# A change to a kernel

A Trainium2 kernel in Tile. Each change is traced through the code before it is run; then its result is given, and at the end why.

## The inputs

From the reference program:

~~~python
kernel_name = 'mk_conv_seq_d2_conv_nchw384_70bf76'
~~~

The reference program's inputs, by name, type and shape:

~~~text
x: float32 [8, 384, 32, 32]
L0_conv_w_qkv: float32 [1152, 384]
L0_conv_b_qkv: float32 [1152]
L0_conv_w_proj: float32 [384, 384]
L0_conv_b_proj: float32 [384]
L0_conv_g1: float32 [384]
L0_conv_beta1: float32 [384]
L0_conv_g2: float32 [384]
L0_conv_beta2: float32 [384]
L0_conv_w_fc1: float32 [1536, 384]
L0_conv_b_fc1: float32 [1536]
L0_conv_w_fc2: float32 [384, 1536]
L0_conv_b_fc2: float32 [384]
L1_conv_dw_w: float32 [384, 1, 7, 7]
L1_conv_dw_b: float32 [384]
L1_conv_ln_w: float32 [384]
L1_conv_ln_b: float32 [384]
L1_conv_w1: float32 [384, 1536]
L1_conv_b1: float32 [1536]
L1_conv_grn_gamma: float32 [1536]
L1_conv_grn_beta: float32 [1536]
L1_conv_w2: float32 [1536, 384]
L1_conv_b2: float32 [384]
~~~

## The kernel

This version passes the check below. Parts that the changes do not touch are left out, as marked.

~~~python
import heapq
from contextlib import ExitStack
import concourse.bass as bass
import concourse.tile as tile
from concourse import mybir
from concourse._compat import with_exitstack
from concourse.masks import make_identity
F32 = mybir.dt.float32
AF = mybir.ActivationFunctionType
ALU = mybir.AluOpType
AX = mybir.AxisListType
P = 128
B, C, H, W = 8, 384, 32, 32
N = H * W
CT = C // P
HEADS, HD = 8, 48
NP = HEADS // 2
HID = 4 * C
HT = HID // P
KS, PAD = 7, 3
HP, WP = H + 2 * PAD, W + 2 * PAD
NH = N // 2
KT = N // P
VW = HD + 1
CM = 2
NC = HT // CM
U = 0.857
SCALE = HD ** -0.5
EPS0, EPS1, GRN_EPS = 1e-5, 1e-6, 1e-6
SUM_LOW, SUM_HIGH = 1e-25, 1e25
FORMS = (
# ... lines 32 to 47 left out
ORDER = (0, NP - 1, 1, 2)
DENSE = []
# ... lines 50 to 52 left out
_WIDTHS = [
# ... lines 54 to 61 left out
NVEC = _n
class Flow:
    def __init__(self):
        self.now, self.n, self.due, self.inside = 0.0, 0, [], False
    def pe(self, us):
        self.now += us
        if self.inside:
            return
        self.inside = True
        while self.due and self.due[0][0] <= self.now:
            at, _, chain, paced = heapq.heappop(self.due)
            self._step(chain, at, paced)
        self.inside = False
    def _step(self, chain, at, paced):
        wait = next(chain, None)
        if wait is not None:
            self.n += 1
            heapq.heappush(self.due, ((at if paced else self.now) + wait, self.n, chain, paced))
    def spawn(self, chain, paced=False):
        self._step(chain, self.now, paced)
        return chain
    def finish(self, chain):
        if chain is None:
            return
        self.due = [d for d in self.due if d[2] is not chain]
        heapq.heapify(self.due)
        inside, self.inside = self.inside, True
        for _ in chain:
            pass
        self.inside = inside
# ... lines 92 to 105 left out
):
    nc = tc.nc
    PSUM = bass.MemoryType.PSUM
    const = ctx.enter_context(tc.tile_pool(name="const", bufs=1))
    one = ctx.enter_context(tc.tile_pool(name="one", bufs=1))
    two = ctx.enter_context(tc.tile_pool(name="two", bufs=2))
    three = ctx.enter_context(tc.tile_pool(name="three", bufs=3))
    ring = ctx.enter_context(tc.tile_pool(name="ring", bufs=9))
    small = ctx.enter_context(tc.tile_pool(name="small", bufs=4))
    dram = ctx.enter_context(tc.tile_pool(name="dram", bufs=4, space=bass.MemoryType.DRAM))
    ps_s = ctx.enter_context(tc.tile_pool(name="ps_s", bufs=2, space=PSUM))
    ps_o = ctx.enter_context(tc.tile_pool(name="ps_o", bufs=4, space=PSUM))
    flow = Flow()
    s_fc2 = dram.tile([P, len(FORMS), 4 * P], F32, tag="s_fc2", bufs=1, name="s_fc2")
    s_w2 = dram.tile([P, len(FORMS), 4 * P], F32, tag="s_w2", bufs=1, name="s_w2")
    s_w1 = dram.tile([P, HT // 2, 4, P], F32, tag="s_w1", bufs=1, name="s_w1")
    def half(h):
        return slice(h * NH, (h + 1) * NH)
    def image_of(t, b):
        return t[b] if isinstance(b, int) else t[bass.ds(b, 1)].rearrange("o c n -> (o c) n")
    def load_x(b, tag):
        xt = one.tile([P, CT, N], F32, tag=tag, name=f"{tag}_{b}")
        src = image_of(x, b).rearrange("(c p) n -> p c n", p=P)
        for h in range(2):
            nc.sync.dma_start(out=xt[:, :, half(h)], in_=src[:, :, half(h)])
        return xt
    vec = const.tile([P, NVEC], F32, name="vec")
    wqkv = const.tile([P, 3 * CT * C], F32, name="wqkv")
    wqk_sb = wqkv[:, : 2 * CT * C].rearrange("p (c m o) -> p c m o", c=CT, o=P)
    wv_sb = wqkv[:, 2 * CT * C :].rearrange("p (c o) -> p c o", c=CT)
    wproj_sb = const.tile([P, CT, C], F32, name="wproj_sb")
    ident = const.tile([P, P], F32, name="ident")
    ones = const.tile([P, P], F32, name="ones")
    eps0 = const.tile([P, 1], F32, name="eps0")
    eps1 = const.tile([P, 1], F32, name="eps1")
    pad = const.tile([P, CT, HP, WP], F32, name="pad")
    v = const.tile([P, KT, HEADS * VW + 64 - VW], F32, name="v")
    attn = const.tile([P, NP, NH], F32, name="attn")
    low = const.tile([P, 1], F32, name="low")
    high = const.tile([P, 1], F32, name="high")
    bqk = const.tile([P, 2 * CT], F32, name="bqk")
    bv = const.tile([P, NP], F32, name="bv")
    bout = const.tile([P, CT], F32, name="bout")
    bfc1 = const.tile([P, HT], F32, name="bfc1_f")
    b1 = const.tile([P, HT], F32, name="b1_f")
    b2 = const.tile([P, CT], F32, name="b2_f")
    def col(name, i):
        at, width = VEC[name]
        assert i < width
        return vec[:, at + i : at + i + 1]
    def inner(ct):
        return pad[:, ct, PAD : PAD + H, PAD : PAD + W]
    def image(ap):
        return ap.rearrange("p (h w) -> p h w", h=H)
    def o_tile(name):
        return ps_o.tile([P, NH], F32, tag="o", name=name)
    def weighted(dst, part, name, k):
        if k == 0:
            nc.vector.tensor_scalar(dst, part, col(name, 0), None, ALU.mult)
        else:
            nc.vector.scalar_tensor_tensor(dst, part, col(name, k), dst, ALU.mult, ALU.add)
    def column_sums(ps, i, weights, rows=slice(0, P)):
        nc.tensor.matmul(out=ps[rows, i : i + 1], lhsT=weights, rhs=ones[:, 0:1], start=True, stop=True)
        flow.pe(0.2)
    def columns(name):
        at, width = VEC[name]
        return vec[:, at : at + width]
    class Weights:
        def __init__(self, plan, held=None):
            self.todo = list(plan)
            self.tiles = {}
            self.held, self.owed = held, 0
            for _ in range(9):
                self.load()
        def release(self):
            self.held = None
            owed, self.owed = self.owed, 0
            for _ in range(owed):
                self.load()
        def load(self):
            if self.todo and self.todo[0][0][0] == self.held:
                self.owed += 1
            elif self.todo:
                key, source = self.todo.pop(0)
                t = ring.tile([P, 6 * P], F32, tag="w", name="_".join(str(k) for k in key))
                if source is not None:
                    nc.sync.dma_start(out=t[:, : source.shape[1]], in_=source)
                self.tiles[key] = t.rearrange("p (k o) -> p k o", o=P)
        def at(self, *key):
            return self.tiles[key]
        def used(self, *key):
            del self.tiles[key]
            self.load()
    def chunk(w, c):
        return w[:, c * 6 * P : (c + 1) * 6 * P]
    RAW = ("A11", "A12", "A21", "A22", "A31", "A32")
    def plan_fc1(tag):
        return [((f"fc1_{tag}", c), chunk(wfc1, c)) for c in range(NC)]
    def plan_fc2(tag):
        return [((f"fc2_{tag}", a), chunk(wfc2, c)) for c, a in enumerate(RAW)]
    def block_of(w, m, k):
        at = ((m - 1) * HT + 4 * (k - 1)) * P
        return w[:, at : at + 4 * P]
    def plan_thirds(name, w, sums):
        plan = []
        for i, form in enumerate(FORMS):
            plain = form[0] == "a"
            plan.append(((name, i), block_of(w, int(form[1]), int(form[2])) if plain else sums[:, i, :]))
        return plan
    def plan_fc2_fast(tag):
        return plan_thirds(f"fc2_{tag}", wfc2, s_fc2)
    def plan_w1(tag, fast=True):
        plan = []
        for i in range(NC):
            plan.append(((f"w1_{tag}", i, "A"), chunk(w1, i)))
            if fast:
                plan.append(((f"w1_{tag}", i, "S"), s_w1[:, i, :, :].rearrange("p j o -> p (j o)")))
        return plan
    def plan_w2(tag, fast=True):
        if fast:
            return plan_thirds(f"w2_{tag}", w2, s_w2)
        return [((f"w2_{tag}", a), chunk(w2, c)) for c, a in enumerate(RAW)]
    def linear(lhsT, rhs, nk, name):
        ps = ps_s.tile([P, N], F32, tag="s", name=name)
        for k in range(nk):
            for h in range(2):
                nc.tensor.matmul(
                    out=ps[:, half(h)],
                    lhsT=lhsT(k),
# ... lines 235 to 237 left out
                )
            flow.pe(2 * U)
        return ps
    def linear_half(lhsT, rhs, nk, h, name):
        ps = o_tile(name)
        for k in range(nk):
            nc.tensor.matmul(out=ps, lhsT=lhsT(k), rhs=rhs(k)[:, half(h)], start=(k == 0), stop=(k == nk - 1))
            flow.pe(U)
        return ps
    def accumulate(bank, pairs):
        for k, (lhsT, rhs) in enumerate(pairs):
            nc.tensor.matmul(out=bank, lhsT=lhsT, rhs=rhs, start=k == 0, stop=k == len(pairs) - 1)
            flow.pe(U)
    table = [None]
    def ln_table():
        if table[0] != "ln":
            nc.scalar.preload_act_table_set("natural_log_exp_and_others")
        table[0] = "ln"
    def other_table(dst, src, function, **kw):
        nc.scalar.activation(dst, src, function, **kw)
        table[0] = None
    def layernorm(src, dst, h, eps, g, name, switch, spare=False, spaced=False, slow=1.0):
        cols = h if isinstance(h, slice) else half(h)
        if isinstance(h, slice):
            h = h.start
        width = cols.stop - cols.start
        if spare:
            a, *squares = (attn[:, i, :width] for i in range(4))
            rstd = a
        else:
            a = one.tile([P, NH], F32, tag="ln_a", name=f"{name}_a{h}")[:, :width]
        nc.vector.tensor_tensor(a, src[:, 0, cols], src[:, 1, cols], ALU.add)
        nc.vector.tensor_tensor(a, a, src[:, 2, cols], ALU.add)
        yield 2.6 * slow
        total = o_tile(f"{name}_sum{h}")[:, :width]
        nc.tensor.matmul(out=total, lhsT=ones, rhs=a, start=True, stop=True)
        flow.pe(U * width / NH)
        yield 0.8
        for ct in range(CT):
            nc.vector.scalar_tensor_tensor(dst[:, ct, cols], total, -1.0 / C, src[:, ct, cols], ALU.mult, ALU.add)
        yield 0.8 * slow
        if not spare:
            squares = [three.tile([P, NH], F32, tag="ln_sq", name=f"{name}_sq{h}_{ct}")[:, :width] for ct in range(CT)]
        for ct in range(CT):
            nc.scalar.activation(squares[ct], dst[:, ct, cols], AF.Square)
            if spaced:
                yield 1.7
        yield 0.8 if spaced else 1.8 * slow
        nc.vector.tensor_tensor(squares[0], squares[0], squares[1], ALU.add)
        nc.vector.tensor_tensor(squares[0], squares[0], squares[2], ALU.add)
        yield 1.8 * slow
        var = o_tile(f"{name}_var{h}")[:, :width]
        nc.tensor.matmul(out=var, lhsT=ones, rhs=squares[0], start=True, stop=True)
        flow.pe(U * width / NH)
        yield 0.8
        if not spare:
            rstd = one.tile([P, NH], F32, tag="ln_rstd", name=f"{name}_rstd{h}")[:, :width]
        if switch:
            ln_table()
        nc.scalar.activation(rstd, var, AF.Ln, bias=eps, scale=1.0 / C)
        nc.scalar.activation(rstd, rstd, AF.Exp, scale=-0.5)
        yield (2.6 if switch else 1.2) * slow
        for ct in range(CT):
            nc.vector.scalar_tensor_tensor(dst[:, ct, cols], dst[:, ct, cols], col(g, ct), rstd, ALU.mult, ALU.mult)
    def abreast(*args, parts=(0, 1)):
        chains = [layernorm(*args[:2], h, *args[2:], spare=(h is parts[1])) for h in parts]
        while chains:
            waits = []
            for chain in list(chains):
                wait = next(chain, None)
                if wait is None:
                    chains.remove(chain)
                else:
                    waits.append(wait)
            if waits:
                yield 1.4 * max(waits)
    def both(*args, slow=1.0):
        for h in range(2):
            yield from layernorm(*args[:2], h, *args[2:], slow=slow)
    def pieces(at):
        for i in range(2 * CT):
            own = 16 * i + (16 if i >= CT else 0)
            other = 64 * (i % 2) + HD
            yield at(NP - 1)[own : own + 16], at(i // 2)[other : other + 16]
    def qk(b, xn):
        big = one.tile([P, HT * N], F32, tag="big", name=f"qk_{b}")
        parts = big[:, : 2 * NP * N].rearrange("p (i m n) -> p i m n", i=2, m=NP)
        for m in range(CT):
            for i in range(2):
                at = i * CT + m
                def evict(dst, ps):
                    nc.scalar.activation(dst, ps, AF.Identity, bias=bqk[:, at : at + 1], scale=1.0 if i else SCALE)
                args = lambda k: wqk_sb[:, k, at, :], lambda k: xn[:, k, :], CT
                if (m, i) != (CT - 1, 1):
                    evict(parts[:, i, m, :], linear(*args, f"qk_{b}_{at}"))
        moves = [(own, other) for i in range(2) for own, other in pieces(lambda m: parts[:, i, m, :])]
        for own, other in moves[:-2]:
            nc.sync.dma_start(out=own, in_=other)
        def last_tile():
            for h in range(2):
                evict(parts[:, 1, CT - 1, half(h)], linear_half(*args, h, f"qk_{b}_last_{h}"))
            for own, other in moves[-2:]:
                nc.sync.dma_start(out=own, in_=other)
        return parts[:, 0], parts[:, 1], last_tile
    def heads(t):
        return v[:, t, : HEADS * VW].rearrange("p (h w) -> p h w", w=VW)
    def values(b, xn):
        for t in range(KT):
            ps = o_tile(f"v_{b}_{t}")
            for k in range(CT):
                nc.tensor.matmul(
                    out=ps[:, :C],
                    lhsT=xn[:, k, t * P : (t + 1) * P],
# ... lines 351 to 353 left out
                )
            flow.pe(3 * U * C / NH)
            nc.scalar.copy(heads(t)[:, :, :HD], ps[:, :C].rearrange("p (h d) -> p h d", h=HEADS))
    def proj(b, xt, qh):
        for ct in range(CT):
            ps = o_tile(f"proj_{b}_{qh}_{ct}")
            for m in range(CT):
                nc.tensor.matmul(
                    out=ps,
                    lhsT=wproj_sb[:, m, ct * P : (ct + 1) * P],
                    rhs=attn[:, m, :],
                    start=(m == 0),
                    stop=(m == CT - 1),
                )
            flow.pe(CT * U)
            nc.vector.scalar_tensor_tensor(
                xt[:, ct, half(qh)], ps, bout[:, ct : ct + 1], xt[:, ct, half(qh)], ALU.add, ALU.add
            )
    def average(b, qh, m, outs, sums, backs):
        tag = f"{b}_{qh}_{m}"
        nc.scalar.copy(attn[:, m, :], outs[0])
        yield 0.6
        nc.vector.tensor_tensor(attn[:, m, :], outs[1], attn[:, m, :], ALU.add)
        at = (qh * NP + m) * 8
        part = sums[:, at : at + 8]
        rows = attn[HD : HD + 65 : 64, m, :]
        nc.sync.dma_start(out=part, in_=rows.rearrange("j (a e) -> j a e", e=8))
        yield 2.8
        inv = small.tile([P, 8], F32, tag="inv", name=f"inv_{tag}")
        nc.vector.reciprocal(inv, part)
        back = backs[m] = dram.tile([2, NH], F32, tag=f"back{m}", name=f"back_{tag}")
# ... lines 385 to 387 left out
        while NP - 1 not in backs:
            yield 1.0
        for i, (own, other) in enumerate(pieces(lambda k: attn[:, k, :])):
            if i // 2 == m:
                nc.sync.dma_start(out=other, in_=own)
        yield 2.0
        r = two.tile([P, NH], F32, tag="r", name=f"r_{tag}")
# ... lines 395 to 400 left out
        yield 2.4
        nc.vector.tensor_tensor(attn[:, m, :], attn[:, m, :], r, ALU.mult)
    def attention(b, xt, qT, kT, last_tile, xn, first=None):
        sums = two.tile([P, 2 * NP * 8], F32, tag="sums", name=f"sums_{b}")
        outs, chains, ps, backs = {}, {}, {}, ({}, {})
        def scores(qh, m, t):
            s = ps_s.tile([P, 2, NH], F32, tag="s", name=f"s_{b}_{qh}_{m}_{t}")
            for j in range(2):
                for i in range(2):
                    k0 = t * P + 64 * i
                    nc.tensor.matmul(
                        out=s[64 * i : 64 * i + 64, j, :],
                        lhsT=kT[64 * j : 64 * j + HD, m, k0 : k0 + 64],
# ... lines 414 to 416 left out
                    )
            flow.pe(U)
            p = three.tile([P, 2, NH], F32, tag="p", name=f"p_{b}_{qh}_{m}_{t}")
            nc.scalar.activation(p, s, AF.Exp)
            return p
        def product(qh, m, t, p):
            if t == 0:
                for i in range(2):
                    outs[i] = o_tile(f"o_{b}_{qh}_{m}_{i}")
            for i in range(2):
                keys = slice(64 * i, 64 * i + 64)
                for j in range(2):
                    at = (2 * m + j) * VW
                    nc.tensor.matmul(
                        out=outs[i][64 * j : 64 * j + 64, :],
                        lhsT=v[keys, t, at : at + 64],
                        rhs=p[keys, j, :],
                        start=(t == 0),
                        stop=(t == KT - 1),
                    )
            flow.pe(U)
            if t == KT - 1:
                chains[qh, m] = flow.spawn(average(b, qh, m, dict(outs), sums, backs[qh]))
        steps = [(qh, m, t) for qh in range(2) for m in ORDER for t in range(KT)]
        ln_table()
        ln = None
        for n in range(len(steps) + 2):
            if n == 2:
                last_tile()
            if n < len(steps):
                ps[n] = scores(*steps[n])
            if n >= 2:
                product(*steps[n - 2], ps.pop(n - 2))
            if n - 2 == len(steps) // 2 + 6:
                flow.finish(first)
                for m in (NP - 1, *range(CT)):
                    flow.finish(chains[0, m])
                proj(b, xt, 0)
                ln = flow.spawn(layernorm(xt, xn, 0, eps0, "g2", f"ln2_{b}", False, spaced=True))
        def rest():
            for m in (NP - 1, *range(CT)):
                flow.finish(chains[1, m])
            for seen, op in ((low, ALU.min), (high, ALU.max)):
                ext = small.tile([P, 1], F32, tag="ext", name=f"ext_{b}_{op.name}")
                nc.vector.tensor_reduce(ext, sums, AX.X, op)
                nc.vector.tensor_tensor(seen, seen, ext, op)
            proj(b, xt, 1)
        return ln, rest
    def exact_attention(xt, qT, kT):
        nc.vector.memset(attn, 0.0)
        for qt in range(N // P):
            for m in range(NP):
                for j in range(2):
                    q0 = qt * P
                    head = 2 * m + j
                    rows = slice(64 * j, 64 * j + HD)
                    tag = f"{qt}_{head}"
                    s = ps_s.tile([P, N], F32, tag="s", name=f"xs_{tag}")
                    for h in range(2):
                        nc.tensor.matmul(
                            out=s[:, half(h)], lhsT=qT[rows, m, q0 : q0 + P], rhs=kT[rows, m, half(h)], start=True, stop=True
                        )
                    nmax = small.tile([P, 1], F32, tag="nmax", name=f"xnmax_{tag}")
                    nc.vector.tensor_reduce(nmax, s, AX.X, ALU.max, negate=True)
                    p = three.tile([P, N], F32, tag="p", name=f"xp_{tag}")
                    rsum = small.tile([P, 1], F32, tag="rsum", name=f"xrsum_{tag}")
                    nc.scalar.activation(p, s, AF.Exp, bias=nmax, accum_out=rsum)
                    nc.vector.reciprocal(rsum, rsum)
                    nc.vector.tensor_scalar(p, p, rsum, None, ALU.mult)
                    pT = three.tile([P, KT, P], F32, tag="p", name=f"xpT_{tag}")
                    for g in range(2):
                        ps = ps_o.tile([P, 4, P], F32, tag="o", name=f"xt_{tag}_{g}")
                        for i in range(4):
                            t = 4 * g + i
                            nc.tensor.transpose(ps[:, i, :], p[:, t * P : (t + 1) * P], ident)
                        nc.scalar.copy(pT[:, 4 * g : 4 * g + 4, :], ps)
                    o = o_tile(f"xo_{tag}")
                    orow = slice(64 * j, 64 * j + HD)
                    for t in range(KT):
                        nc.tensor.matmul(
                            out=o[orow, :P],
                            lhsT=v[:, t, head * VW : head * VW + HD],
# ... lines 499 to 501 left out
                        )
                    nc.vector.tensor_copy(attn[orow, m, q0 % NH : q0 % NH + P], o[orow, :P])
            if (qt + 1) * P % NH == 0:
                for own, other in pieces(lambda k: attn[:, k, :]):
                    nc.sync.dma_start(out=other, in_=own)
                proj("x", xt, qt * P // NH)
    def gelu_half(hid, m, h, xn, weights, wname, name):
        w = weights.at(wname, m // CM)[:, m % CM * CT : (m % CM + 1) * CT, :]
        ps = linear_half(lambda k: w[:, k, :], lambda k: xn[:, k, :], CT, h, f"{name}_{h}_{m}")
        other_table(hid[:, m, half(h)], ps, AF.Gelu, bias=bfc1[:, m : m + 1])
    def difference(dst, more, less):
        nc.scalar.mul(dst, less, -1.0)
        nc.gpsimd.dma_start(out=dst, in_=more, accum_op=ALU.add)
    def pad_half(xt, r, n):
        rows = slice(n * H // 2, (n + 1) * H // 2)
        nc.scalar.copy(inner(r)[:, rows, :], xt[:, r, half(n)].rearrange("p (h w) -> p h w", w=W))
    def add_first(xt, r, n, bank):
        dst = xt[:, r, half(n)]
        nc.vector.scalar_tensor_tensor(dst, bank, col("bfc2", r), dst, ALU.add, ALU.add)
    def mlp(b, xt, xn, weights, tag, ln, rest, before_fc2):
        hid = one.tile([P, HT * N], F32, tag="big", name=f"hid_{b}").rearrange("p (m n) -> p m n", m=HT)
        e = [three.tile([P, 2, NH], F32, tag="p", name=f"fc2_e_{b}_{i}") for i in range(2)]
        wa = f"fc1_{tag}"
        flow.finish(ln)
        for m in range(HT):
            gelu_half(hid, m, 0, xn, weights, wa, f"fc1_{b}")
            if m == 3 and rest:
                rest()
                ln = flow.spawn(layernorm(xt, xn, 1, eps0, "g2", f"ln2_{b}", True))
        flow.finish(ln)
        for m in range(HT):
            gelu_half(hid, m, 1, xn, weights, wa, f"fc1_{b}")
# ... lines 534 to 540 left out
        bias = lambda r: col("bfc2", r)
        by_thirds(xt, hid, e, True, weights, f"fc2_{tag}", bias, lambda r, n: pad_half(xt, r, n), f"fc2_{b}")
    def by_thirds(xt, hid, e, made, weights, wname, column, done, name):
# ... lines 544 to 547 left out
        spare = three.tile([P, 2, NH], F32, tag="p", name=f"{name}_spare")
        count = iter(range(len(FORMS)))
        def product(pairs):
            n = next(count)
            if n % 2:
                bank = ps_s.tile([P, 2, NH], F32, tag="s", name=f"{name}_p{n}")[:, 0, :]
            else:
                bank = o_tile(f"{name}_p{n}")
            w = weights.at(wname, n)
            accumulate(bank, [(w[:, k, :], pairs[k // 2][:, k % 2, :]) for k in range(4)])
            weights.used(wname, n)
            return bank
        def copy(dst, bank):
            nc.scalar.copy(dst, bank)
            return dst
        def temporary(key):
            return two.tile([P, NH], F32, tag="r", name=f"{name}_{key}")
        def bias(r, dst, part):
            nc.vector.scalar_tensor_tensor(dst, part, column(r), dst, ALU.add, ALU.add)
        def op(dst, x, y, which=ALU.add):
            nc.vector.tensor_tensor(dst, x, y, which)
        def both_pairs(dst, x, y, which=ALU.add):
            for i in range(2):
                op(dst[i], x[i], y[i], which)
                yield 1.6
        def adding(dst, src):
            for i in range(2):
                nc.gpsimd.dma_start(out=dst[i], in_=src[i], accum_op=ALU.add)
# ... lines 576 to 635 left out
    def mlp_by_halves(b, xt, xn, weights, ln, rest, between):
        hid = one.tile([P, HT * N], F32, tag="big", name=f"hid_{b}").rearrange("p (m n) -> p m n", m=HT)
# ... lines 638 to 658 left out
    def keep(b, xt):
        kept = dram.tile([C, N], F32, tag="kept", name=f"kept_{b}")
        nc.sync.dma_start(out=kept.rearrange("(c p) n -> p c n", p=P), in_=xt)
        return kept
    def convolution(acc, us, slow=0, y0=0, y1=H, ready=tuple(range(CT))):
        done = [0] * CT
        ct, n = None, 0
# ... lines 666 to 680 left out
    def block_differences(acc):
        b11, b12, b21, b22 = (acc[:, s, half(n)] for s in range(2) for n in range(2))
        t1, t2, t3, t4 = (attn[:, i, :] for i in range(4))
        yield 3.0
        for dst, one_, other in ((t1, b12, b11), (t2, b22, t1), (t3, b22, b12), (t4, b21, t2)):
            nc.vector.tensor_tensor(dst, one_, other, ALU.subtract)
            yield 1.2
    def grn_up(b, acc, weights, tag):
        y = one.tile([P, HT * N], F32, tag="big", name=f"y_{b}").rearrange("p (m n) -> p m n", m=HT)
        gx = small.tile([P, HT], F32, tag="gx", name=f"gx_{b}")
# ... lines 691 to 694 left out
        def finish(m):
            other_table(y[:, m, :], y[:, m, :], AF.Gelu, bias=b1[:, m : m + 1])
        def squares(i):
            for m in (i, i + HT // 2):
                waste = spent[i].rearrange("p a n -> p (a n)")
                nc.scalar.activation(waste, y[:, m, :], AF.Square, accum_out=gx[:, m : m + 1])
        for i in range(HT // 2):
# ... lines 702 to 705 left out
            spent[i] = ps_s.tile([P, 2, NH], F32, tag="s", name=f"h_{b}_{i}_5")
            p5 = spent[i][:, 0, :]
            c11, c12, c21, c22 = (y[:, m, half(n)] for m in (i, j) for n in range(2))
            def product(*pairs):
                bank = o_tile(f"h_{b}_{i}")
                accumulate(bank, list(pairs))
                return bank
            def plus(dst, bank, part):
                nc.vector.tensor_tensor(dst, bank, part, ALU.add)
# ... lines 715 to 733 left out
    def grn_up_straight(b, acc, weights, tag):
        y = one.tile([P, HT * N], F32, tag="big", name=f"y_{b}").rearrange("p (m n) -> p m n", m=HT)
        gx = small.tile([P, HT], F32, tag="gx", name=f"gx_{b}")
        for i in range(HT // 2):
            raw = weights.at(f"w1_{tag}", i, "A")
            for m, tiles in ((i, (0, 1, 2)), (i + HT // 2, (5, 3, 4))):
                ps = linear(lambda k: raw[:, tiles[k], :], lambda k: acc[:, k, :], CT, f"h_{b}_{m}")
                other_table(y[:, m, :], ps, AF.Gelu, bias=b1[:, m : m + 1])
                nc.scalar.activation(ps, y[:, m, :], AF.Square, accum_out=gx[:, m : m + 1])
            weights.used(f"w1_{tag}", i, "A")
        return y, gx
    def grn_down_straight(b, y, kept, weights, tag, index, todo):
        rows = [r for r, _ in todo]
        res = []
        def load():
            if len(res) < len(todo):
                r, part = todo[len(res)]
                t = three.tile([P, NH], F32, tag="res", name=f"res_{b}_{r}_{part.start}")[:, : part.stop - part.start]
                nc.sync.dma_start(out=t, in_=kept[r * P : (r + 1) * P, part])
                res.append(t)
        for _ in range(3):
            load()
        for n, (r, part) in enumerate(todo):
# ... lines 757 to 771 left out
    LAST = [slice(i * W, j * W) for i, j in ((0, 13), (13, 22), (22, 32))]
    def places():
        def flat(t):
            return t.rearrange("p c n -> p (c n)")
        na, nb = LAST[0].stop, N - LAST[0].stop
        spans_a = [(flat(one.tile([P, CT, N], F32, tag="xn", name="y_xn")), 6), (flat(v), 6)]
        spans_b = [(flat(one.tile([P, CT, N], F32, tag=tag, name=f"y_{tag}")), 5) for tag in ("x", "acc")]
        spans_b += [(flat(three.tile([P, 2, NH], F32, tag="p", name=f"y_p{i}")), 1) for i in range(2)]
        a = [t[:, i * na : (i + 1) * na] for t, n in spans_a for i in range(n)]
        b = [t[:, i * nb : (i + 1) * nb] for t, n in spans_b for i in range(n)]
        def at(k, part):
            if part.start == 0:
                return a[k]
            return b[k][:, part.start - na : part.stop - na]
        return at
    def last_up(acc, y, n, gx, weights):
        part, wa = LAST[n], f"w1_{B - 1}_{n}"
# ... lines 789 to 800 left out
    def grn_scale(b, gx, weights, tag, y=None):
# ... lines 802 to 806 left out
        mean = small.tile([P, 1], F32, tag="gmean", name=f"gmean_{b}")
# ... lines 808 to 810 left out
        scale = small.tile([P, HT], F32, tag="gscale", name=f"gscale_{b}")
# ... lines 812 to 822 left out
    row_scale = {}
    def scaled(b, w, key, spare=False):
        s = (int(key[2]) - 1) * HT // 2
        if spare:
            for k in range(HT // 2):
                nc.scalar.mul(w[:, k, :], w[:, k, :], row_scale[b][:, s + k : s + k + 1])
            return w
        factors = row_scale[b][:, s : s + HT // 2].unsqueeze(2).to_broadcast((P, HT // 2, P))
        nc.vector.tensor_tensor(w, w, factors, ALU.mult)
        return w
    def load_kept(b, kept):
        t = one.tile([P, CT, N], F32, tag="x", name=f"kept_{b}")
        nc.sync.dma_start(out=t, in_=kept.rearrange("(c p) n -> p c n", p=P))
        return t
    def grn_down(b, y, xt, weights, tag, index):
        e = [three.tile([P, 2, NH], F32, tag="p", name=f"w2_e_{b}_{i}") for i in range(2)]
        def done(r, n):
            nc.sync.dma_start(out=image_of(out, index)[r * P : (r + 1) * P, half(n)], in_=xt[:, r, half(n)])
        by_thirds(xt, y, e, False, weights, f"w2_{tag}", lambda r: b2[:, r : r + 1], done, f"o2_{b}")
    def sequence(*chains):
        for chain in chains:
            yield from chain
    def after(first, chain, us=0):
        if us:
            yield us
        while first is not None and first.gi_frame is not None:
            yield 1.0
        yield from chain
    def load_wqkv():
        nc.scalar.dma_start(out=wv_sb, in_=wv.rearrange("p (c o) -> p c o", c=CT))
        nc.scalar.dma_start(out=wqk_sb, in_=wqk.rearrange("p (c m o) -> p c m o", c=CT, o=P))
    def folds(weights):
        t = two.tile([P, NH], F32, tag="r", name="wv_beta1")[:, :C]
        for k in range(CT):
            weighted(t, wv_sb[:, k, :], "beta1", k)
        u = one.tile([P, CT, N], F32, tag="acc", name="fc1_beta2").rearrange("p c n -> p (c n)")
# ... lines 859 to 878 left out
        for ct in range(CT):
# ... lines 880 to 888 left out
    def prepare(weights):
        def blocks(name):
            t = one.tile([P, CT, N], F32, tag="acc", name=name).rearrange("p c n -> p (c n)")
            return t.rearrange("p (j k o) -> p j k o", j=4, o=P)
        def sums(t):
            a11, a21, a22, a12 = (t[:, j] for j in range(4))
            nc.vector.tensor_tensor(a22, a21, a22, ALU.add)
            nc.vector.tensor_tensor(a21, a11, a21, ALU.subtract)
            nc.vector.tensor_tensor(a11, a22, a11, ALU.subtract)
            nc.vector.tensor_tensor(a12, a12, a11, ALU.subtract)
        order = ("S2", "S3", "S1", "S4")
        def load_blocks(w, name, *which):
            t = one.tile([P, CT, N], F32, tag="acc", name=name).rearrange("p c n -> p (c n)")
            parts = []
            for j, (m, k) in enumerate(which):
                parts.append(t[:, j * 4 * P : (j + 1) * 4 * P])
                nc.gpsimd.dma_start(out=parts[j], in_=block_of(w, m, k))
            return parts
        def spare(name):
            return three.tile([P, NH], F32, tag="res", name=name)
        def sub(dst, x, y):
            nc.vector.tensor_tensor(dst, x, y, ALU.subtract)
        def add(dst, x, y):
            nc.vector.tensor_tensor(dst, x, y, ALU.add)
        def forms(name, w, store):
            def keep_form(i, t):
                nc.gpsimd.dma_start(out=store[:, i, :], in_=t)
# ... lines 916 to 935 left out
            yield 2.0
            nc.vector.tensor_scalar(a12, a12, -1.0, None, ALU.mult)
            keep_form(12, a12)
            nc.vector.tensor_scalar(a23, a23, -1.0, None, ALU.mult)
            keep_form(14, a23)
            a21, a22, a31, a32, a33, a12 = load_blocks(w, f"{name}_b", (2, 1), (2, 2), (3, 1), (3, 2), (3, 3), (1, 2))
            x, y = spare(f"{name}_v"), spare(f"{name}_w")
            nc.gpsimd.dma_start(out=x, in_=block_of(w, 2, 3))
            yield 18.0
            add(x, x, a33)
# ... lines 946 to 957 left out
            keep_form(1, a32)
        yield from forms("fc2", wfc2, s_fc2)
        weights.release()
        t = blocks("w1_sums")
        tiles = w1.rearrange("p (i a o) -> p i a o", a=6, o=P)
        for j, a in enumerate((0, 5, 3, 1)):
            nc.gpsimd.dma_start(out=t[:, j], in_=tiles[:, :, a, :])
        yield 12.0
        sums(t)
        yield 4.0
        for j, key in enumerate(order):
            nc.gpsimd.dma_start(out=s_w1[:, :, int(key[1]) - 1, :], in_=t[:, j])
        for i in range(0, HT // 2, CT):
            t = one.tile([P, CT, N], F32, tag="acc", name=f"w1_lnb_{i}").rearrange("p c n -> p (c n)")
            t = t[:, : CT * 6 * P]
            nc.gpsimd.dma_start(out=t, in_=w1[:, i * 6 * P : (i + CT) * 6 * P])
            t = t.rearrange("p (i a o) -> p i a o", a=6, o=P)
            yield 10.0
            ps = o_tile(f"b1_{i}")
            for r, order in enumerate(((0, 1, 2), (5, 3, 4))):
                dst = t[:, :, order[0], :]
                nc.vector.tensor_scalar(dst, dst, col("lnb", 0), None, ALU.mult)
                for k in (1, 2):
                    nc.vector.scalar_tensor_tensor(dst, t[:, :, order[k], :], col("lnb", k), dst, ALU.mult, ALU.add)
            yield 3.0
            for r, a in enumerate((0, 5)):
                for k in range(CT):
                    column_sums(ps, r * CT + k, t[:, k, a, :])
                m = i + r * HT // 2
                nc.vector.tensor_tensor(b1[:, m : m + CT], ps[:, r * CT : (r + 1) * CT], columns("b1")[:, m : m + CT], ALU.add)
        for r in range(CT):
            t = blocks(f"w2_gbeta_{r}")
            for s in range(2):
                nc.gpsimd.dma_start(out=t[:, s], in_=chunk(w2, 2 * r + s).rearrange("p (k o) -> p k o", o=P))
            yield 8.0
            h = HT // 2
            for s in range(2):
                g = columns("gbeta")[:, s * h : (s + 1) * h].unsqueeze(2).to_broadcast((P, h, P))
                nc.vector.tensor_tensor(t[:, s], t[:, s], g, ALU.mult)
            nc.vector.tensor_tensor(t[:, 0], t[:, 0], t[:, 1], ALU.add)
            for k in range(1, h):
                nc.vector.tensor_tensor(t[:, 0, 0, :], t[:, 0, 0, :], t[:, 0, k, :], ALU.add)
            yield 4.0
            ps = o_tile(f"b2_{r}")
            column_sums(ps, 0, t[:, 0, 0, :])
            nc.vector.tensor_tensor(b2[:, r : r + 1], ps[:, :1], col("b2", r), ALU.add)
        yield from forms("w2", w2, s_w2)
    def main():
        nc.gpsimd.memset(ones, 1.0)
        nc.gpsimd.memset(eps0, EPS0)
        nc.gpsimd.memset(eps1, EPS1)
        xn = load_x(0, "xn")
        nc.scalar.dma_start(out=vec, in_=vecs)
        load_wqkv()
        ln_table()
        flow.finish(abreast(xn, xn, eps0, "g1", "ln1_0", False))
        nc.scalar.dma_start(out=wproj_sb, in_=wproj.rearrange("p (c o) -> p c o", c=CT))
        xt = load_x(0, "x")
        for t in range(KT):
            nc.gpsimd.memset(v[:, t, :], 1.0)
        nc.gpsimd.memset(bv, 0.0)
        nc.gpsimd.memset(pad, 0.0)
        nc.gpsimd.memset(low, 1.0)
        nc.gpsimd.memset(high, 1.0)
        make_identity(nc, ident)
        plan = plan_fc1(0) + plan_fc2_fast(0)
        for b in range(1, B):
            if b < B - 1:
                plan += plan_fc1(b) + plan_fc2_fast(b)
            else:
                for h in range(2):
                    plan += plan_fc1(f"{b}_{h}") + plan_fc2(f"{b}_{h}")
            plan += plan_w1(b - 1, b < B - 1)
            if b == B - 1:
                plan += plan_w1(f"{b}_0", False)
            plan += plan_w2(b - 1, b < B - 1)
        plan += plan_w1(f"{B - 1}_1", False) + plan_w1(f"{B - 1}_2", False)
        plan += plan_w2(f"{B - 2}_b", False)[4:] + plan_w2(B - 1, False)
        weights = Weights(plan, "fc2_0")
        t = three.tile([P, 2, NH], F32, tag="p", name="wqk_beta1").rearrange("p a n -> p (a n)")[:, : 2 * C]
        for k in range(CT):
            weighted(t, wqk_sb[:, k, :, :].rearrange("p m o -> p (m o)"), "beta1", k)
        values(0, xn)
        ps = o_tile("bqk")
        for i in range(2 * CT):
            column_sums(ps, i, t[:, i * P : (i + 1) * P])
        nc.vector.tensor_tensor(bqk, ps[:, : 2 * CT], columns("bqk"), ALU.add)
        nc.vector.tensor_scalar(bqk[:, :CT], bqk[:, :CT], SCALE, None, ALU.mult)
        state = {"xn": xn, "conv": None, "acc": None, "norm1": None, "norm3": None}
        kept = {}
        def start_conv(b, us, slow=0):
            state["acc"] = one.tile([P, CT, N], F32, tag="acc", name=f"acc_{b}")
            state["conv"] = flow.spawn(convolution(state["acc"], us, slow), paced=True)
        def next_norms(b, ln=None):
            if b > 0:
                acc = state["acc"]
                flow.finish(state["conv"])
                norm = abreast(acc, acc, eps1, "lnw", f"ln3_{b - 1}", True)
                norm = sequence(norm, block_differences(acc)) if b < B - 1 else after(ln, norm)
                state["norm3"] = flow.spawn(norm)
            if b + 1 < B:
                xn = state["xn"] = load_x(b + 1, "xn")
                state["norm1"] = flow.spawn(
                    after(state["norm3"], both(xn, xn, eps0, "g1", f"ln1_{b + 1}", True, slow=1.8), 24 if b else 6)
                )
        def next_values(b):
            if b < B:
                flow.finish(state["norm1"])
                values(b, state["xn"])
        last = wqkv[:, : CT * N].rearrange("p (c n) -> p c n", c=CT)
        def last_norm(part, slow):
            return layernorm(last, last, part, eps1, "lnw", f"ln3_{B - 1}", True, slow=slow)
        ready = [], []
        def last_convolution(h, ct, ln=None):
            if ct < 0:
                next_norms(B - 1, ln)
                return
            ready[h].append(ct)
            if ct == 0:
                rows = (LAST[0].stop // W, H) if h else (0, LAST[0].stop // W)
                conv = convolution(last, 0.86 if h else 0.6, 0, *rows, ready[h])
                state["conv"] = flow.spawn(after(state["conv"], conv), paced=True)
                if h == 0:
                    state["norm_a"] = flow.spawn(after(state["conv"], last_norm(LAST[0], 2.0)))
        for b in range(B):
            qT, kT, last_tile = qk(b, state["xn"])
            if b == 0:
                folding = flow.spawn(folds(weights))
                preparing = flow.spawn(after(folding, prepare(weights)))
            xn = one.tile([P, CT, N], F32, tag="xn", name=f"xn2_{b}")
            ln2, rest = attention(b, xt, qT, kT, last_tile, xn, folding if b == 0 else None)
            if b < B - 1:
                mlp(b, xt, xn, weights, b, ln2, rest, lambda: next_norms(b))
            else:
                acc = state["acc"]
                mlp_by_halves(b, xt, xn, weights, ln2, rest, last_convolution)
            kept[b] = keep(b, xt)
            if b + 1 < B:
                acc = state["acc"]
            if b == 0:
                xt = load_x(b + 1, "x")
# ... lines 1099 to 1102 left out
            if b < B - 1:
                xt = load_kept(b - 1, kept.pop(b - 1))
            flow.finish(state["norm3"])
            if b < B - 1:
                y, gx = grn_up(b - 1, acc, weights, b - 1)
                start_conv(b, 1.46 if b == B - 2 else 1.8, 10)
                scale = flow.spawn(grn_scale(b - 1, gx, weights, b - 1, y))
                next_values(b + 1)
                flow.finish(scale)
                grn_down(b - 1, y, xt, weights, b - 1, b - 1)
                xt = load_x(b + 1, "x")
            else:
                norm_b = flow.spawn(after(state["conv"], last_norm(LAST[1], 1.0)))
                norm_c = flow.spawn(after(norm_b, last_norm(LAST[2], 1.2)))
                y, gx = grn_up_straight(b - 1, acc, weights, b - 1)
                scale = flow.spawn(grn_scale(b - 1, gx, weights, b - 1))
                flow.finish(state["norm_a"])
                sums = small.tile([P, CT, HT], F32, tag="gx_last", bufs=1, name="gx_last")
                y_last = places()
                last_up(last, y_last, 0, sums, weights)
                flow.finish(scale)
                halves = lambda k, part: y[:, k, part]
                blocks = [(r, half(n)) for r in range(CT) for n in range(2)]
                args = b - 1, halves, kept[b - 1], weights
                grn_down_straight(*args, b - 1, b - 1, blocks[:-1])
        flow.finish(state["conv"])
        flow.finish(norm_b)
        last_up(last, y_last, 1, sums, weights)
# ... lines 1131 to 1135 left out
        for i in range(1, CT):
            nc.vector.tensor_tensor(gx, gx, sums[:, i, :], ALU.add)
        scale = flow.spawn(grn_scale(B - 1, gx, weights, B - 1))
        grn_down_straight(*args, f"{B - 2}_b", B - 2, blocks[-1:])
        flow.finish(scale)
        blocks = [(r, part) for r in range(CT) for part in LAST]
        grn_down_straight(B - 1, y_last, kept[B - 1], weights, B - 1, B - 1, blocks)
    engines = {nc.tensor.engine, nc.vector.engine, nc.scalar.engine, nc.gpsimd.engine, nc.sync.engine}
    with tc.manual_schedule(engines=engines):
        main()
    def exact_path():
        load_wqkv()
        with tc.For_i(0, B) as b:
# ... lines 1149 to 1156 left out
            xn = one.tile([P, CT, N], F32, tag="xn", name="xn2_x")
# ... lines 1158 to 1161 left out
            acc = one.tile([P, CT, N], F32, tag="acc", name="acc_x")
# ... lines 1163 to 1168 left out
    fine = small.tile([P, 2], F32, tag="fine", name="fine")
# ... lines 1170 to 1174 left out
    again = small.tile([P, 1], mybir.dt.int32, tag="again", name="again")
# ... lines 1176 to 1180 left out
def _vectors(i):
    import numpy as np
    def tiles(a):
        a = np.asarray(a)
        return a.reshape(-1, P).T
    def pairs(a):
        a = np.asarray(a)
        t = np.zeros((NP, 2, 64), a.dtype)
        t[:, :, :HD] = a.reshape(NP, 2, HD)
        return t.reshape(NP, P).T
    bqkv = np.asarray(i["L0_conv_b_qkv"])
    parts = {
        "bqk": np.concatenate([tiles(bqkv[:C][DENSE]), tiles(bqkv[C : 2 * C][DENSE])], 1),
        "bv": pairs(bqkv[2 * C :]),
        "bproj": tiles(i["L0_conv_b_proj"]),
        "g1": tiles(i["L0_conv_g1"]),
        "beta1": tiles(i["L0_conv_beta1"]),
        "g2": tiles(i["L0_conv_g2"]),
# ... lines 1199 to 1211 left out
def _arrays(i):
    import numpy as np
    def rows(a):
        a = np.asarray(a)
        return a.reshape(-1, P, a.shape[1]).transpose(1, 0, 2).reshape(P, -1)
    def columns(a):
        a = np.asarray(a)
        return a.reshape(-1, P, a.shape[1] // P, P).transpose(1, 2, 0, 3).reshape(P, -1)
    def in_pairs(a):
        a = np.asarray(a).reshape(CT, P, 2, HT // 2, P)
        order = ((0, 0), (1, 0), (2, 0), (1, 1), (2, 1), (0, 1))
        return np.stack([a[k, :, r] for k, r in order], 2).reshape(P, -1)
# ... lines 1224 to 1235 left out
def kernel(**inputs):
# ... lines 1237 to 1240 left out
    arrays, args = {}, []
    for name, a in _arrays(inputs).items():
        a = np.ascontiguousarray(a)
        arrays[f"in_{name}"] = a
        args.append(nc.dram_tensor(f"in_{name}", a.shape, mybir.dt.from_np(a.dtype), kind="ExternalInput").ap())
    args.append(nc.dram_tensor("out_y", (B, C, N), F32, kind="ExternalOutput").ap())
# ... lines 1247 to 1251 left out
~~~

## The check

Each version is built for the chip and then run in the instruction-level simulator with its race detector on. The run must end, and the outputs must be finite and agree with the reference within bounds. A version can fail by a data race, a semaphore race, a deadlock, NaN or inf, wrong values, a read of memory that it has not written, or a refusal by the build. The simulator fills memory that was never written with NaN and refuses most reads of bytes that still belong to an earlier tile. Tile gives a tile its slot at its first write; tiles of one tag take their slots in the order in which the code first writes them, while other ready work may be reordered; a deadlock over slots is found when the kernel is built.

## Change 1, to the kernel above

~~~diff
--- before.py
+++ after.py
@@ -256,25 +256,47 @@
     def other_table(dst, src, function, **kw):
         nc.scalar.activation(dst, src, function, **kw)
         table[0] = None
-    def layernorm(src, dst, h, eps, g, name, switch, spare=False, spaced=False, slow=1.0):
+    def token_sums(t, name, fold):
+        width = t.shape[-1]
+        if fold is None:
+            total = o_tile(name)[:, :width]
+            nc.tensor.matmul(out=total, lhsT=ones, rhs=t, start=True, stop=True)
+            flow.pe(U * width / NH)
+            return [(total, slice(0, width))]
+        rows = [slice(0, 64), slice(64, P)]
+        parts = [(fold, slice(0, width))]
+        if fold == "columns":
+            parts = [(j, slice(j * width // 2, (j + 1) * width // 2)) for j in range(2)]
+        for j, cols in parts:
+            nc.gpsimd.dma_start(out=t[rows[j], cols], in_=t[rows[1 - j], cols], accum_op=ALU.add)
+        yield 4.5
+        totals = []
+        for j, cols in parts:
+            total = o_tile(f"{name}_{j}")[:, : cols.stop - cols.start]
+            for i in rows:
+                nc.tensor.matmul(out=total[i, :], lhsT=ones[rows[j], :64], rhs=t[rows[j], cols], start=True, stop=True)
+            flow.pe(U * width / NH / 2)
+            totals.append((total, cols))
+        return totals
+    def layernorm(src, dst, h, eps, g, name, switch, spare=None, spaced=False, slow=1.0, fold=None):
         cols = h if isinstance(h, slice) else half(h)
         if isinstance(h, slice):
             h = h.start
         width = cols.stop - cols.start
         if spare:
-            a, *squares = (attn[:, i, :width] for i in range(4))
+            a, *squares = (t[:, :width] for t in spare())
             rstd = a
         else:
             a = one.tile([P, NH], F32, tag="ln_a", name=f"{name}_a{h}")[:, :width]
         nc.vector.tensor_tensor(a, src[:, 0, cols], src[:, 1, cols], ALU.add)
         nc.vector.tensor_tensor(a, a, src[:, 2, cols], ALU.add)
         yield 2.6 * slow
-        total = o_tile(f"{name}_sum{h}")[:, :width]
-        nc.tensor.matmul(out=total, lhsT=ones, rhs=a, start=True, stop=True)
-        flow.pe(U * width / NH)
+        totals = yield from token_sums(a, f"{name}_sum{h}", fold)
         yield 0.8
         for ct in range(CT):
-            nc.vector.scalar_tensor_tensor(dst[:, ct, cols], total, -1.0 / C, src[:, ct, cols], ALU.mult, ALU.add)
+            for total, part in totals:
+                to, of = dst[:, ct, cols][:, part], src[:, ct, cols][:, part]
+                nc.vector.scalar_tensor_tensor(to, total, -1.0 / C, of, ALU.mult, ALU.add)
         yield 0.8 * slow
         if not spare:
             squares = [three.tile([P, NH], F32, tag="ln_sq", name=f"{name}_sq{h}_{ct}")[:, :width] for ct in range(CT)]
@@ -286,21 +308,26 @@
         nc.vector.tensor_tensor(squares[0], squares[0], squares[1], ALU.add)
         nc.vector.tensor_tensor(squares[0], squares[0], squares[2], ALU.add)
         yield 1.8 * slow
-        var = o_tile(f"{name}_var{h}")[:, :width]
-        nc.tensor.matmul(out=var, lhsT=ones, rhs=squares[0], start=True, stop=True)
-        flow.pe(U * width / NH)
+        totals = yield from token_sums(squares[0], f"{name}_var{h}", fold)
         yield 0.8
         if not spare:
             rstd = one.tile([P, NH], F32, tag="ln_rstd", name=f"{name}_rstd{h}")[:, :width]
         if switch:
             ln_table()
-        nc.scalar.activation(rstd, var, AF.Ln, bias=eps, scale=1.0 / C)
+        for var, part in totals:
+            nc.scalar.activation(rstd[:, part], var, AF.Ln, bias=eps, scale=1.0 / C)
         nc.scalar.activation(rstd, rstd, AF.Exp, scale=-0.5)
         yield (2.6 if switch else 1.2) * slow
         for ct in range(CT):
             nc.vector.scalar_tensor_tensor(dst[:, ct, cols], dst[:, ct, cols], col(g, ct), rstd, ALU.mult, ALU.mult)
-    def abreast(*args, parts=(0, 1)):
-        chains = [layernorm(*args[:2], h, *args[2:], spare=(h is parts[1])) for h in parts]
+    def averages():
+        return [attn[:, i, :] for i in range(4)]
+    def weight_places(name):
+        return [three.tile([P, 2, NH], F32, tag="p", name=f"{name}_{i}")[:, j, :] for i in range(2) for j in range(2)]
+    def abreast(*args, places=averages, fold=True, factor=1.4):
+        chains = [
+            layernorm(*args[:2], h, *args[2:], spare=places if h else None, fold=h if fold else None) for h in range(2)
+        ]
         while chains:
             waits = []
             for chain in list(chains):
@@ -310,7 +337,7 @@
                 else:
                     waits.append(wait)
             if waits:
-                yield 1.4 * max(waits)
+                yield factor * max(waits)
     def both(*args, slow=1.0):
         for h in range(2):
             yield from layernorm(*args[:2], h, *args[2:], slow=slow)
@@ -452,7 +479,7 @@
                 for m in (NP - 1, *range(CT)):
                     flow.finish(chains[0, m])
                 proj(b, xt, 0)
-                ln = flow.spawn(layernorm(xt, xn, 0, eps0, "g2", f"ln2_{b}", False, spaced=True))
+                ln = flow.spawn(layernorm(xt, xn, 0, eps0, "g2", f"ln2_{b}", False, spaced=True, fold="columns"))
         def rest():
             for m in (NP - 1, *range(CT)):
                 flow.finish(chains[1, m])
@@ -1010,7 +1037,7 @@
         nc.scalar.dma_start(out=vec, in_=vecs)
         load_wqkv()
         ln_table()
-        flow.finish(abreast(xn, xn, eps0, "g1", "ln1_0", False))
+        flow.finish(abreast(xn, xn, eps0, "g1", "ln1_0", False, fold=False))
         nc.scalar.dma_start(out=wproj_sb, in_=wproj.rearrange("p (c o) -> p c o", c=CT))
         xt = load_x(0, "x")
         for t in range(KT):
@@ -1057,9 +1084,10 @@
                 state["norm3"] = flow.spawn(norm)
             if b + 1 < B:
                 xn = state["xn"] = load_x(b + 1, "xn")
-                state["norm1"] = flow.spawn(
-                    after(state["norm3"], both(xn, xn, eps0, "g1", f"ln1_{b + 1}", True, slow=1.8), 24 if b else 6)
-                )
+                name = f"ln1_{b + 1}"
+                places = (lambda: weight_places(name)) if b else averages
+                norm = abreast(xn, xn, eps0, "g1", name, True, places=places, factor=1.8)
+                state["norm1"] = flow.spawn(after(state["norm3"], norm, 24 if b else 6))
         def next_values(b):
             if b < B:
                 flow.finish(state["norm1"])
~~~

### Trace

1. Hunks in order.
- `token_sums` is new. It takes one or two `o` tiles (one PSUM bank each), accumulating DMAs inside `t`, and matmuls with K=64, M=64.
- `layernorm` gets `spare` as a callable and a `fold` argument. Its subtract and its Ln now loop over `(tile, columns)` parts.
- `averages` gives four `attn` slices. `weight_places` gives four halves of two `p` tiles (tag with 3 slots).
- `abreast` gets `places`, `fold`, `factor`, and loses `parts`.
- The ln2 of the first half uses `fold="columns"`. ln1_0 uses `fold=False`.
- norm1 goes from `both` to `abreast`, with `averages` at b=0 and `p` tiles for b≥1.

2. Generator mechanics. Does `totals = yield from token_sums(...)` deliver a list when no fold is wanted? The function contains a `yield`, so it is a generator. With `fold is None` it returns `[(total, slice(0, width))]` without yielding, and `yield from` takes that value. The default `fold=None` covers `last_norm` and `both`. `fold=h` with h=0 is tested by `is None`, not by truth, so 0 folds. `spare=places if h else None` gives h=1 the callable, as the old `parts[1]` did.

3. Arithmetic with fold=0. The DMA is `out=t[0:64], in_=t[64:128]` with add, so row p<64 holds t[p]+t[p+64]. Two matmuls then use `ones[0:64, :64]` and `t[0:64]`, writing `total[0:64]` and `total[64:128]`. Each sums 64 folded rows, which is the sum of all 128, and every output partition gets it. fold=1 mirrors this with rows 64–127 for both operands; `ones` is all 1.0 there.

4. Arithmetic with "columns", width 512. j=0 covers columns 0–255 and adds rows 64–127 into rows 0–63. j=1 covers 256–511 and adds rows 0–63 into rows 64–127. Does one DMA write what the other reads? j=0 touches only columns below 256 and j=1 only those from 256 up, so they are disjoint in both read and write. Each matmul reads `t[rows[j], cols]`, exactly the folded piece. The consumers use `dst[:, ct, cols][:, part]` and `rstd[:, part]`; the two parts cover all 512 columns before Exp reads `rstd`.

5. PSUM flags and banks. Both matmuls of one total have `start=True`. The Trainium skill's PSUM page says a first matmul clears only the quadrants it writes in its bank; the outputs are quadrants 0–1, then 2–3, so the second does not disturb the first. The same page warns that different row tiles must not write one bank at once. Both matmuls of a total use the same rows j, and j=0 and j=1 have separate `o` tiles; two live tiles never share a bank. `abreast` with h=0 and h=1 also uses separate tiles.

6. DMA legality and order. The accumulating DMA is issued from `nc.gpsimd`, which the skill's DMA page requires for accumulation, and both sides are F32 in SBUF. The source and destination partitions differ, so no byte is both. The DVE write of `a` before it, the PE read after it, and the later ACT rewrite of `rstd = a` are accesses to tracked tiles, and Tile puts the semaphores there. `adding` already has the same form. The DMA page's warning about an accumulate beside another access of the same bytes is met by those waits, since no other instruction touches the same bytes of `t` meanwhile.

7. `o` slots: 4. In attention two `outs` are open, and "columns" takes two more, which makes four. Can the next `outs` pair block PE with no release coming? The readers of the totals are emitted 0.8 after the matmuls, and a `flow.pe(U)` of 0.857 passes that point. The previous `outs` are read at spawn and after 0.6, also within one `scores` call. Those DVE and ACT readers depend on matmuls already queued, so they drain and release the slots.

8. norm1 abreast holds two totals for 0.8·1.8 = 1.44 instead of one, during fc2 or `grn_up`. norm3 abreast already held two for 0.8·1.4 during fc2. Each call of `product` in `grn_up` takes one `o` tile, evacuated by `plus` and others; the exact lines are left out. No printed line makes a DVE op ahead of the totals' readers depend on a blocked PE matmul.

9. `attn` as scratch. At b=0 norm1 uses `averages`. It starts in `next_norms(0)` through `before_fc2`, after `rest()` at m==3 has emitted `proj(b, xt, 1)`, the last reader of `attn`. There is no norm3 at b=0, and the next attention comes after `next_values(1)` finishes norm1. For b from 1 to 6 `block_differences` leaves t1..t4 in `attn` for `grn_up`, and norm1 uses `p` instead.

10. `p` slots: 3. mlp has two `e` tiles and `by_thirds` has `spare`, three in all. Does `weight_places` ask for two while these still have work to come? norm1 waits for 24 and for norm3. norm3's rounds sum to 2.6+4.5+0.8+0.8+1.8+1.8+4.5+0.8+2.6 = 20.2, times 1.4 = 28.3, plus 7.8 in `block_differences`, about 36. Rounding to PE calls and the poll of 1.0 brings it to the low forties. `keep_form(14)` shows at least 15 forms; 15·4·0.857 = 51. So norm1 begins late in fc2, possibly before its end.

11. If the start does fall before the end, the DVE write of `a` waits for old readers of an `e` or spare tile. It is a cycle only if those readers are later DVE ops or depend on one. The lines that order the `e` uses are left out of `by_thirds`, so this cannot be closed fully; no printed line forms the cycle.

12. Later `p` users. `next_values(b + 1)` finishes norm1 before `grn_down` creates its own `e`, and the next attention comes later still. The last norm1 is at b=6, so `y_p` in `places` does not meet it. `name` is local to each `next_norms` call, so the lambda binds the right one.

13. Remaining names. `parts=` on `abreast` is gone; the printed callers do not pass it, and any caller in `exact_path` is left out. `ln_a` and `ln_rstd` keep one slot, used by one chain at a time as norm1 follows norm3.

14. Weighing. Arithmetic, banks and DMA order hold on the printed lines. The riskiest new access is the `p` tiles of `weight_places` beside fc2's three; it is held off by `after(state["norm3"], norm, 24 if b else 6)` and ended by `flow.finish(state["norm1"])`. A deadlock there is the remaining risk; the forecast is a pass.

Verdict before the run: it passes the check (chance of passing: 66 in 100).

### Result

The version deadlocked.

~~~text
DeadlockException: Deadlock detected!
Tile ln1_2_1_3389 (needed by I-3478, InstActivation from kernel.py::304) is waiting for a slot of tag 'p' of pool 'three' (bufs=3); all of that tag's slots are held by ln1_2_0_3386, ln1_2_0_3387, ln1_2_1_3388.
Tile w1_0_5_S_3522 (needed by I-3523, InstDMACopy from kernel.py::192) is waiting for a slot of tag 'w' of pool 'ring' (bufs=9); all of that tag's slots are held by w1_0_1_A_3334, w1_0_1_S_3348, w1_0_2_A_3359, w1_0_2_S_3375, w1_0_3_A_3393, w1_0_3_S_3407, w1_0_4_A_3418, w1_0_4_S_3480, w1_0_5_A_3482.
Tile h_0_1_3509 (needed by I-3510, InstMatmult from kernel.py::249) is waiting for a slot of tag 'o' of pool 'ps_o' (bufs=4); all of that tag's slots are held by h_0_1_3485, h_0_1_3491, h_0_1_3500, h_0_1_3504.
If the tiles on a line above must be live at the same time, raise bufs= for their tag or give some of them another tag.
  line 1275, in kernel: with tile.TileContext(nc) as tc:
~~~

## Trying a fix

The first line of the message shows one `abreast` norm holding all three `p` slots: `ln1_2_0_3386`, `ln1_2_0_3387` and `ln1_2_1_3388`. `ln1_2_1_3389`, first written by activation I-3478, finds none. In `weight_places` the call `three.tile(...)` stands inside both comprehension loops, so it makes one tile per (i, j): four tiles, each half used, not two tiles halved. They serve `a` and the three squares; the third `AF.Square` needs the fourth, while every release needs later operations of the same norm. The `h_0_1` and `w1_0_5_S` waits likely follow from the blocked scalar queue. The repair tried here is to allocate once per i and then take both halves. Raising `bufs` would only pay for unused halves. No other printed comprehension allocates per half.

~~~diff
--- before.py
+++ after.py
@@ -324,5 +324,6 @@
         return [attn[:, i, :] for i in range(4)]
     def weight_places(name):
-        return [three.tile([P, 2, NH], F32, tag="p", name=f"{name}_{i}")[:, j, :] for i in range(2) for j in range(2)]
+        tiles = [three.tile([P, 2, NH], F32, tag="p", name=f"{name}_{i}") for i in range(2)]
+        return [t[:, j, :] for t in tiles for j in range(2)]
     def abreast(*args, places=averages, fold=True, factor=1.4):
         chains = [
~~~

Two `p` tiles now fit in three slots, and `grn_down` asks for its own only after `flow.finish(state["norm1"])`. The four halves are disjoint, so the arithmetic is unchanged. The remaining risk is the `o` tag: two totals of the norm can be open beside the products of `grn_up`, with four slots and partly unprinted readers, and the first deadlock could have hidden that. The message shows the norm running during `grn_up`, with no tile of fc2 holding a `p` slot by then. A pass is more likely than not. Chance of passing: 77 in 100.

The patched version passed the check.

The run confirms the count: with one `three.tile` call per i the check passes, though the patched version was not run on a chip. The patch cures the fault. It gives up nothing of the change: the norm's two halves still run abreast, the second with four halves of `p` tiles as scratch, and no order is added. No other printed place needs mending. That the `h_0_1` and `w1_0_5_S` waits followed from the blocked scalar queue remains likely; the pass shows only that they went with it.

## Why change 1 failed

An allocation in the element expression of a comprehension is made once for every combination of its loop variables, and each call makes a tile that needs a slot of its own from its first write; slicing a half out of it shares nothing. That rule comes from the code and the message. Before the change `norm1` went through `both`, which took its scratch under `ln_a`, `ln_sq` and `ln_rstd` and nothing under `p`.

On a chip. The build stops while the instructions are being ordered, so no program exists and nothing reaches a chip.

The trace in hindsight. Step 1 went wrong: it recorded `weight_places` as giving "four halves of two `p` tiles". That took the intent from `name=f"{name}_{i}"` and `[:, j, :]` without running the comprehension, and step 10 inherited the count of two. Running it by hand for (0,0), (0,1), (1,0), (1,1) and setting the calls against the 3 slots that step 10 itself names would have settled the case.

Steps 10 and 11 did pick the right tag and a deadlock there, and step 14 named it as the remaining risk, but they looked for it against fc2's `e` and `spare` tiles. All the holders are tiles of the norm itself. The timing sums in step 10 (20.2, 28.3, 7.8) recount correctly, but they bear only on when norm1 starts; a later start leaves the number of tiles as it is.

Step 9's `averages` path is sound on this point: it slices the one `attn` tile.

To carry over. When a change gets scratch from a comprehension that calls `pool.tile`, count the calls by running every loop variable, including those that appear only in the slice, and compare the tiles live together with the tag's `bufs`.
